# A change to a kernel

A Trainium2 kernel in raw Bass. Each change is traced through the code before it is run; then its result is given, and at the end why.

## The inputs

From the reference program:

~~~python
kernel_name = 'mk_adaln_ffn_d1_seqx_r4_e95f4a'
_drawn_inputs = setup_inputs
def setup_inputs(seed: int=0):
    np.random.seed(seed)
    _w = jnp.asarray
    def _rec_inputs():
        import jax
        import jax.numpy as jnp
        _rk = jax.random.key(seed)
        x = -7.109e-05 + 0.9999 * jax.random.normal(jax.random.fold_in(_rk, 1), (64, 64, 1024), jnp.float32)
        _lenS = 64 - jax.random.randint(jax.random.fold_in(_rk, 7), (64,), 0, max(1, 64 // 4) + 1, jnp.int32)
        _lenS2 = 64 - jax.random.randint(jax.random.fold_in(_rk, 8), (64,), 0, max(1, 64 // 4) + 1, jnp.int32)
        itok_B_0_15 = jax.random.randint(jax.random.fold_in(_rk, 11), (64,), 0, 16, jnp.int32)
        return (x, itok_B_0_15)
    x, itok_B_0_15 = _rec_inputs()
    def _L0_cond_setup():
        import jax, jax.numpy as jnp
        import numpy as np
        B, C, T = (64, 64, 1024)
        S, D = (16, 64)
        key = jax.random.key(seed)
        k1, k2, k3 = jax.random.split(key, 3)
        x = jax.random.normal(k1, (B, C, T), dtype=jnp.float32)
        condition = jax.random.randint(k2, (B,), 0, S, dtype=jnp.int64)
        bound = float(np.sqrt(6.0 / C))
        weights = jax.random.uniform(k3, (S, C, D), dtype=jnp.float32, minval=-bound, maxval=bound)
        return {'x': x, 'condition': condition, 'weights': weights}
    _L0_cond_all = _L0_cond_setup()
    _L0_cond_in = {k: v for k, v in _L0_cond_all.items() if k in ('weights',)}
    del _L0_cond_all
    def _L0_ffn_setup():
        import jax, jax.numpy as jnp
        import numpy as np
        BATCH, SEQ, D = (2, 512, 1024)
        K, TOPK, RANK = (64, 16, 16)
        ALPHA = 32.0
        SCALING = ALPHA / RANK
        key = jax.random.key(seed)
        k1, k2, k3, k4 = jax.random.split(key, 4)
        x = jax.random.normal(k1, (BATCH, SEQ, D), dtype=jnp.float32)
        A = jax.random.normal(k2, (K, RANK, D), dtype=jnp.float32) * 0.02
        B = jax.random.normal(k3, (K, D, RANK), dtype=jnp.float32) * 0.02
        Wr = jax.random.normal(k4, (K, D), dtype=jnp.float32) * 0.02
        return {'x': x, 'A': A, 'B': B, 'Wr': Wr}
    _L0_ffn_all = _L0_ffn_setup()
    _L0_ffn_in = {k: v for k, v in _L0_ffn_all.items() if k in ('A', 'B', 'Wr')}
    del _L0_ffn_all
    return {'x': x, 'itok_B_0_15': itok_B_0_15, 'L0_cond_weights': _L0_cond_in['weights'], 'L0_ffn_A': _L0_ffn_in['A'], 'L0_ffn_B': _L0_ffn_in['B'], 'L0_ffn_Wr': _L0_ffn_in['Wr']}
def setup_inputs(seed=0):
    import zlib
    import numpy as np
    out = dict(_drawn_inputs(seed))
    spreads = {}
    factors = {}
    for name, (base, spread) in spreads.items():
        noise = np.random.default_rng([zlib.crc32(name.encode()), seed]).standard_normal(out[name].shape)
        drawn = base * np.exp(spread * noise) if base else spread * noise
        out[name] = jnp.asarray(drawn.astype(out[name].dtype))
    for name, factor in factors.items():
        out[name] = (out[name] * factor).astype(out[name].dtype)
    return out
~~~

## The kernel

This version passes the check below. Parts that the changes do not touch are left out, as marked.

~~~python
from collections import deque
from contextlib import ExitStack
import concourse.bass as bass
from concourse import mybir
F32 = mybir.dt.float32
F32R = mybir.dt.float32r
I32 = mybir.dt.int32
ALU = mybir.AluOpType
AXIS = mybir.AxisListType
ACT = mybir.ActivationFunctionType
NS = 4
NW = 9
NO = 8
UNITS = 56
WARM = 11
SPREAD = [1, 3, 4, 7, 16, 18, 20, 22]
SENT = -3.4028234663852886e38
TWO = [(), (4, 6), (4, 6), (4, 6)]
LEVEL = (4, 6)
USED = [[*range(28)] + [n for m in range(7) for n in (
    range(56 + 7 * LEVEL.index(m), 63 + 7 * LEVEL.index(m)) if m in TWO[s] else range(28 + 4 * m, 32 + 4 * m))]
    for s in range(NS)]
BASE = [sum(len(u) for u in USED[:s]) for s in range(NS + 1)]
FIRST = ["P2", "P1", "P5", "P3", "P6", "P7", "P4"]
SECOND = ["Q2", "Q1", "Q6", "Q7", "Q4", "Q5", "Q3"]
USES1 = ["y21", "y11", "T1", "y22", "T2", "T3", "T4"]
USES2 = ["G12", "G11", "S2", "S3", "G22", "S1", "S4"]
CHAIN = {"P5", "P3", "P7", "P4", "Q6", "Q7", "Q4", "Q3"}
INTO = {"Q2": (4, 0), "Q1": (4, 0), "Q6": (4, 1), "Q7": (0, 1), "Q4": (0, 0), "Q5": (0, 1), "Q3": (4, 1)}
FORMS = ["b11", "b21", "t2", "t1", "t3", "b22", "t4"]
# ... lines 31 to 33 left out
MADE = [0, 6, 1, 4, 2, 3, 5]
MADE_AT = {4: [16, 17, 20, 21, 22, 23, 24], 6: [0, 2, 4, 6, 12, 13, 15]}
HEAD = [(0, 0, 0), (0, 0, 1), (1, 0, 0), (1, 0, 1), (2, 0, 0), (0, 1, 0), (1, 1, 0), (2, 0, 1), (3, 0, 0), (2, 1, 0),
# ... lines 37 to 40 left out
EARLY, LATE = ((0, 1), (2,), (3,), ()), ((), (0,), (1,), (2, 3))
NONE = ((), (), (), ())
def steps(s, m):
    return 7 if m in TWO[s] else 4
def cond_step(s, m, i):
    step = 4 * m + i
    if s + 1 == NS or i > 3:
        return None
    if s == 0:
        return SPREAD.index(step) if step in SPREAD else None
    return step // 3 if step in range(2, 24, 3) else None
def splits_first(s, m, j):
# ... lines 53 to 66 left out
def splits_second(s, m, c):
    if m == 3 and 4 in TWO[s]:
        return [("G22", k) for k in ((0, 1), (2,), (3,), (4,))[c]]
    if m == 4 and 4 in TWO[s]:
        return [("G22", c + 5)] if c < 2 else [("S1", c - 2)] if c < 6 else []
    if m == 5 and 6 in TWO[s]:
        return [("S4", k) for k in ((0,), (1, 2), (3,), (4,))[c]]
    if m == 6 and 6 in TWO[s]:
        return [("S4", c + 5)] if c < 2 else [("y21", c - 2)] if c < 6 and s + 1 < NS else []
    if m < 6:
        return [(USES2[m + 1], c)]
    return [("y21", c)] if s + 1 < NS else []
def places():
    spare = deque([*range(NO), NO + 4, NO + 5])
    at, before, holder, nth = {}, {}, {}, {}
    def take(name, s, c):
        k = spare.popleft()
        at[name, s, c], before[name, s, c], holder[k] = k, holder.get(k), (name, s, c)
        nth[name, s, c] = len(nth) + 1
    def give(name, s):
        spare.extend(at[name, s, c] for c in range(4))
    for c in range(4):
        take("y21", 0, c)
    for s in range(NS):
        for m in range(7):
            for j in range(4):
                if s == 0 and m >= 5:
                    for k in (NO + 4, NO + 5):
                        if k in spare:
                            spare.remove(k)
# ... lines 97 to 110 left out
        if s == 0:
            spare.extend(range(NO, NO + 4))
    last = {k: [key for key, place in at.items() if place == k and key[1] == 0][-1] for k in (NO + 4, NO + 5)}
    return at, before, nth, last
AT, BEFORE, NTH, LAST_XO = places()
def tile_done(s, m, j):
    return 49 * s + 7 * m + (j + 1 if j < 3 else 7)
def chunk_done(s, m, c):
    return 49 * s + 7 * m + 4 + c
def chunk_done2(s, m, c):
    return 7 * sum(k not in TWO[r] for r in range(s + 1) for k in range(7 if r < s else m)) + 4 + c
def tile_done2(s, m, i):
    return chunk_done2(s, m, 0) - 4 + (i + 1 if i < 3 else 7)
def form_done(s, m, k):
    return 7 * level_before(s, m) + k + 1
def level_before(s, m):
    return sum(len(TWO[r]) for r in range(s)) + TWO[s].index(m)
def split_done(name, s, c):
    m = USES2.index(name) if name in USES2 else 0
    return sum(steps(r, m) for r in range(s)) + c + 1
def outs():
    order = []
    for s in range(NS):
        for m in range(7):
            if m in TWO[s]:
                order += [(s, m, 0, 0), (s, m - 1, 3, 1), *((s, m, i, 0) for i in range(1, 7))]
            elif m + 1 in TWO[s]:
                order += [(s, m, i, r) for i, r in ((0, 0), (1, 0), (0, 1), (1, 1), (2, 0), (3, 0), (2, 1))]
            else:
                order += [(s, m, i, 0) for i in range(4)]
    return {key: n + 1 for n, key in enumerate(order)}
OUTS = outs()
def out_done(s, m, i, r=0):
    return OUTS[s, m, i, r]
def unit_use(n):
    s = max(s for s in range(NS) if BASE[s] <= n)
    return s, USED[s][n - BASE[s]]
def rows_number(s, i, a):
    if s:
        return 16 * s + 2 * i + 2 - a
    return 5 + COND0_ORDER.index((i, a))
def rows_all(s, r, a):
    return 4 if (s, r, a) == (0, 0, 1) else rows_number(s, 4 * r + 3, a)
def f(t):
    return t.bitcast(F32)
def adaln_ffn(nc, x, cond, wts, A, B, Wr, ident, out):
    Wd = nc.dram_tensor("Wd", (UNITS + 14, 128, 1024), F32, kind="Internal").ap()
    xf = x.rearrange("b c t -> (b c) t")
    of = out.rearrange("b c t -> (b c) t")
    with ExitStack() as ctx:
        def sb(name, shape, dt):
            return ctx.enter_context(nc.sbuf_tensor(name, shape, dt))
        def pb(name, shape):
            return ctx.enter_context(nc.psum_tensor(name, shape, F32))
        def sem(name):
            return ctx.enter_context(nc.semaphore(name))
        R = sb("R", [128, 2, 8, 512], F32)
        Cq = sb("Cq", [128, 4, 4, 512], F32)
        Op = sb("Op", [128, NO, 2, 512], F32R)
        Wt = sb("Wt", [128, NW, 2, 512], F32R)
        Q = sb("Q", [128, 8, 1024], F32)
        u = sb("u", [128, 4, 512], F32)
        with nc.sbuf_tensor("BR", [128, 3, 4, 512], F32) as BR:
# ... lines 174 to 176 left out
        with nc.sbuf_tensor("xc", [128, 2, 1024], F32) as xc:
# ... lines 178 to 181 left out
        SG = sb("SG", [128, 2, 512], F32)
        sS = sb("sS", [128, 512], F32)
        G = sb("G", [128, 4, 2, 64], F32)
# ... lines 185 to 195 left out
        S = pb("S", [128, 512])
        T = pb("T", [128, 4, 128])
        p_first, p_second, p_cond, p_two = sem("p_first"), sem("p_second"), sem("p_cond"), sem("p_two")
        p_score, p_sturn, p_gturn = sem("p_score"), sem("p_sturn"), sem("p_gturn")
        a_hi, a_whi, a_rows = sem("a_hi"), sem("a_whi"), sem("a_rows")
        a_prod = {name: sem(f"a_{name}") for name in ("P2", "P1", "P5", "P3")}
        a_s, a_sc, a_exp, a_sg, a_wr = sem("a_s"), sem("a_sc"), sem("a_exp"), sem("a_sg"), sem("a_wr")
        v_lo = {name: sem(f"v_lo_{name}") for name in [*USES1, "y12", *USES2]}
        v_wlo = sem("v_wlo")
        v_prod = {name: sem(f"v_{name}") for name in ("P1", "P6", "P7", "P4")}
        v_t1, v_t2, v_t3, v_t4 = sem("v_t1"), sem("v_t2"), sem("v_t3"), sem("v_t4")
        v_asum = sem("v_asum")
        v_bsum = {name: sem(f"v_{name}") for name in ("T1b", "T2b", "T3b", "T4b")}
        v_gate = [sem(f"v_gate{q}") for q in range(4)]
        v_s1, v_s2, v_s3, v_s4 = sem("v_s1"), sem("v_s2"), sem("v_s3"), sem("v_s4")
        v_two = sem("v_two")
        v_wsum, v_made, a_made = sem("v_wsum"), sem("v_made"), sem("a_made")
        v_out, v_top, v_wbd, v_wr = sem("v_out"), sem("v_top"), sem("v_wbd"), sem("v_wr")
        g_zero = sem("g_zero")
        l_cn, l_id, l_wr = sem("l_cn"), sem("l_id"), sem("l_wr")
        l_x0 = [[sem(f"l_x0{i}{a}") for a in range(2)] for i in range(8)]
        l_x1 = [sem(f"l_x1{n}") for n in range(4)]
        l_an = [[sem(f"l_an{i}{t}") for t in range(2 if i < 4 else 1)] for i in range(8)]
        l_b = [sem(f"l_b{i}") for i in range(4)]
        l_xc = [sem(f"l_xc{i}") for i in range(2)]
        l_w = [sem(f"l_w{i}") for i in range(8)]
        l_q = [sem(f"l_q{i}") for i in range(8)]
        o_q = [sem(f"o_q{i}") for i in range(8)]
        l_t = [sem(f"l_t{i}") for i in range(NW)]
        o_t = [sem(f"o_t{i}") for i in range(NW)]
        o_two = [sem("o_two0"), sem("o_two1")]
        o_made = [sem(f"o_made{i}") for i in range(4)]
        block = ctx.enter_context(nc.Block())
        raws = [BR[:, 0], BR[:, 1], BR[:, 2], u]
        x0 = [raws[i // 2][:, 2 * (i % 2):2 * (i % 2) + 2, :].rearrange("p a b -> p (a b)") for i in range(8)]
        Wa = xc[:, 0, :].rearrange("p (v d) -> p v d", d=64)
        Sw = SG[:, 0, :].rearrange("p (c k) -> p c k", k=64)
        banks = [Cb[:, 0, :], Cb[:, 1, :], S[:, :], T[:, :, :].rearrange("p a n -> p (a n)")]
        def y(k, lo, hi):
            return R[:, k // 2, 4 * (k % 2) + lo:4 * (k % 2) + hi, :]
        def s2_place(s, c):
            return u[:, c, :] if s else R[:, 1, 4 + c, :]
        def part(key, a):
            k = AT[key]
            if key[0] in USES2 and USES2.index(key[0]) in TWO[key[1]]:
                return (Op[:, k, a, :] if k < NO else Ox[:, k - NO, a, :]).rearrange("p (c n) -> p c n", n=256)
            return Op[:, k, a, :] if k < NO else Ox[:, k - NO, a, :] if k < NO + 4 else Xo[:, k - NO - 4, a, :]
        def quarter(block, name):
            c, n = {"b11": (0, 0), "b12": (0, 1), "b21": (1, 0), "b22": (1, 1), "t1": (0, 1), "t2": (0, 0),
                    "t3": (1, 1), "t4": (1, 0)}[name]
            return block[:, 2 * c:2 * c + 2, 256 * n:256 * n + 256]
        def weight2(m, k):
            c, n = [(0, 0), (1, 0), (1, 1), (0, 0), (0, 1), (1, 0), (1, 1)][k]
            return (u if m == 4 else raws[2])[:, 2 * c:2 * c + 2, 256 * n:256 * n + 256]
        def made(m, n):
            if m == 4:
                return raws[1 - n % 4 // 2][:, 2 * (n % 2):2 * (n % 2) + 2, :].rearrange("p a n -> p (a n)")
            return xc[:, n % 2, :]
        def made_before(m):
            return 7 * LEVEL.index(m)
        def stored(m, n):
            return (o_made[n % 4], 16 * (n // 4 + 1)) if m == 4 else (o_made[n % 2], 16 * (n // 2 + 3))
        def made_part(m, n, a):
            return made(m, n)[:, 512 * a:512 * a + 512].rearrange("p (c n) -> p c n", n=256)
        def out2(m, r):
            (tile, half), (t, n) = INTO[SECOND[m]], INTO2[r]
            at = 512 * half + 256 * t
            return Q[:, tile + 2 * n:tile + 2 * n + 2, at:at + 256]
        def places2(m):
            return (Cq[:, 1, :, :], Cq[:, 3, :, :]) if m == 4 else (Cq[:, 2, :, :], u[:, :, :])
        def source(name, s, c):
            if s == 0 and name == "y21":
                return banks[c]
            if name == "S2":
                return s2_place(s, c)
            if name in USES2 and USES2.index(name) in TWO[s]:
                return quarter(places2(USES2.index(name))[FORMS[c][0] == "t"], FORMS[c])
            if name in ("G12", "G22", "G11", "S1", "S3", "S4"):
                return Cq[:, {"G12": 2, "G22": 1, "G11": 3, "S1": 0, "S3": 3, "S4": 2}[name], c, :]
            k = {"y11": 0, "T1": 0, "T2": 0, "y21": 1, "T4": 1, "y12": 2, "T3": 2, "y22": 3}[name]
            return y(k, c, c + 1)[:, 0, :]
        def unit_source(n):
            m, j = n // 4, n % 4
            if m < 7:
                return (Q[:, j, 512:1024], Q[:, j, 0:512], Cq[:, 2, j, :], Q[:, j, 512:1024], Q[:, j, 0:512],
                        Q[:, j + 4, 0:512], Q[:, j + 4, 512:1024])[m]
            return (u[:, j, :], BR[:, 0, j, :], BR[:, 0, j, :], BR[:, 1, j, :], u[:, j, :], BR[:, 0, j, :],
                    BR[:, 2, j, :])[m - 7]
        def w_landed(n):
            return 16 * len([i for i in range(UNITS, n + 1) if i % NW == n % NW])
        def w_used(n):
            s, i = unit_use(n)
            if i >= UNITS:
                return p_two, form_done(s, LEVEL[(i - UNITS) // 7], (i - UNITS) % 7)
            m, j = i // 4, i % 4
            return (p_first, tile_done(s, m, j)) if m < 7 else (p_second, chunk_done2(s, m - 7, j))
        def operand_used(name, s, c):
            if name == "y12":
                return p_score, 7 * s + 4 + c
            if name in USES1:
                return p_first, chunk_done(s, USES1.index(name), c)
            if USES2.index(name) in TWO[s]:
                return p_two, form_done(s, USES2.index(name), c)
            return p_second, chunk_done2(s, USES2.index(name), c)
        def bank_read(s, m, j, second):
            if second and m or not second and not m:
                s, m, second = (s, m - 1, True) if second else (s - 1, 6, True)
            else:
                m, second = (6, False) if second else (m - 1, False)
            if second and m in TWO[s]:
                return v_out, (out_done(s, m, 1), out_done(s, m, 6), out_done(s, m, 5), out_done(s, m - 1, 3, 1))[j]
            if second:
                return v_out, out_done(s, m, j)
            return (v_prod if FIRST[m] in v_prod else a_prod)[FIRST[m]], 4 * s + j + 1
        def an_landed(i, a):
            return (l_an[i][0], 16) if i >= 4 else (l_an[i][a], 32 if (i, a) == (0, 1) else 16)
        def x0_load(e, i, a):
            e.dma_start(x0[i][:, 512 * a:512 * a + 512], xf[128 * i:128 * i + 128, 512 * a:512 * a + 512]
                        ).then_inc(l_x0[i][a], 16)
        def x1_load(e, n):
            lo, b = 2 * (n % 2), n // 2
            e.dma_start(raws[lo // 2].rearrange("p (i a) n -> p i a n", a=2)[:, 0:2, 1, 256 * b:256 * b + 256],
                        xf[128 * lo:128 * lo + 256, 512 + 256 * b:768 + 256 * b].rearrange("(i p) n -> p i n", p=128)
                        ).then_inc(l_x1[n], 16)
        def an_load(e, i, a, n=1):
            e.dma_start(Q[:, i, 512 * a:512 * (a + n)], A[i, :, 512 * a:512 * (a + n)]).then_inc(l_an[i][a], 16)
        @block.sync
        def _(e):
            which_regs = [e.alloc_register(f"w{b}") for b in range(8)]
            loaded = [UNITS]
            def weights_load(used):
                while loaded[0] < BASE[NS] and loaded[0] - NW < used:
                    n = loaded[0]
                    k, had = n % NW, n - NW
                    e.wait_ge(*w_used(had))
                    if had < UNITS:
                        e.wait_ge(o_t[k], 16 * (had // NW + 1))
                    i = unit_use(n)[1]
                    if n < BASE[2] and i < UNITS:
                        e.wait_ge(o_t[i % NW], 16 * (i // NW + 1))
                    elif n < BASE[2]:
                        m, at = LEVEL[(i - UNITS) // 7], MADE.index((i - UNITS) % 7)
                        e.wait_ge(*stored(m, at))
                    e.dma_start(f(Wt[:, k, :, :]).rearrange("p a b -> p (a b)"), Wd[i]).then_inc(l_t[k], 16)
                    loaded[0] += 1
            def unit_store(n):
                e.wait_ge(v_wlo, n + 1)
                e.dma_start(Wd[n], f(Wt[:, n % NW, :, :]).rearrange("p a b -> p (a b)")).then_inc(o_t[n % NW], 16)
            def made_store(m, n):
                e.wait_ge(v_made, made_before(m) + n + 1)
                e.dma_start(Wd[UNITS + 7 * LEVEL.index(m) + MADE[n]], made(m, n)).then_inc(o_made[n % 4 if m == 4 else n % 2], 16)
            def cond_weights(s, half):
                e.load(which_regs, cnd[0:1, 16 * s + 8 * half:16 * s + 8 * half + 8])
                which = [e.snap(r, min_val=0, max_val=15) for r in which_regs]
                for b in range(8):
                    i, h = 4 * half + b // 2, b % 2
                    e.wait_ge(p_cond, rows_number(s - 1, i, 0 if s > 1 or i < 4 else 1))
                    e.dma_start(wbd[64 * h:64 * h + 64, i, 64 * h:64 * h + 64],
                                wts[64 * h:64 * h + 64, bass.ds(which[b], 1), :].rearrange("c a d -> c (a d)")
                                ).then_inc(l_w[i], 16)
            def x_load(s, i):
                k, n = i % 2, 8 * s + i
                if i >= 2:
                    e.wait_ge(p_cond, rows_number(s, i - 2, 0))
                elif s > 1:
                    e.wait_ge(p_cond, rows_number(s - 1, 6 + i, 0))
                    if s == 2:
                        e.wait_ge(*stored(6, 6 - i))
                else:
                    e.wait_ge(*operand_used(*LAST_XO[NO + 4 + k]))
                e.dma_start(xc[:, k, :], xf[128 * n:128 * n + 128, :]).then_inc(l_xc[k], 16)
            def q_load(s, i):
                n = 8 * s + i
                e.dma_start(Q[:, i, :], xf[128 * n:128 * n + 128, :]).then_inc(l_q[i], 16)
            def q_store(s, i, lo, hi):
                n = 8 * s + i
                e.dma_start(of[128 * n:128 * n + 128, lo:hi], Q[:, i, lo:hi]).then_inc(o_q[i], 16)
            e.dma_start(cnd[:, :], cond.rearrange("(a b) -> a b", a=1)).then_inc(l_cn, 16)
            x1_load(e, 0)
            x1_load(e, 2)
            e.dma_start(Q[0:64, 0, 512:1024], A[0, 0:64, 512:1024]).then_inc(l_an[0][1], 16)
            an_load(e, 1, 1)
            x0_load(e, 1, 0)
            e.dma_start(SG[:, 0, :], Wr).then_inc(l_wr, 16)
            x0_load(e, 3, 0)
            an_load(e, 4, 0, 2)
            x0_load(e, 4, 0)
            x0_load(e, 5, 0)
            an_load(e, 6, 0, 2)
            x0_load(e, 6, 0)
            x0_load(e, 7, 0)
            an_load(e, 3, 0)
            an_load(e, 7, 0, 2)
            e.dma_start(idn[:, :], ident[:, :]).then_inc(l_id, 16)
            for i in range(4, 8):
                x0_load(e, i, 1)
            for n in range(4):
                unit_store(n)
            e.wait_ge(l_cn, 16)
            e.wait_ge(g_zero, 2)
            for s in range(NS):
                more = s + 1 < NS
                for m in range(7):
                    for j in range(4):
                        step = 4 * m + j
                        weights_load(BASE[s] + step)
                        if s == 1 and step - 1 in MADE_AT[6]:
                            made_store(6, MADE_AT[6].index(step - 1))
                        if s == 0 and 6 <= step < 10:
                            q = 9 - step
                            e.wait_ge(a_rows, max(rows_all(0, q // 2, 0), rows_all(0, q // 2, 1)))
                            e.dma_start(raws[q].rearrange("p a b -> p (a b)"),
                                        B[(1, 1, 0, 0)[q], (0, 1, 1, 0)[q]]).then_inc(l_b[q], 16)
                        if s and 8 <= step < 16:
                            if step < 12:
                                e.wait_ge(o_q[step - 8], 16 * s)
# ... lines 412 to 417 left out
                        if s == 0 and 16 <= step < 20:
                            e.wait_ge(v_wlo, 17 + j)
                            q_load(0, j)
                        if s == 0 and 24 <= step < 28:
                            e.wait_ge(v_wlo, 25 + j)
                            q_load(0, 4 + j)
                        if more and step in (16, 20):
# ... lines 425 to 429 left out
                for m, name in enumerate(SECOND):
                    for i in range(steps(s, m)):
                        step = 4 * m + i
                        weights_load(BASE[s] + USED[s].index(UNITS + 7 * LEVEL.index(m) + i if m in TWO[s] else 28 + 4 * m))
                        if s == 0 and step - 1 in MADE_AT[4]:
                            made_store(4, MADE_AT[4].index(step - 1))
                        if s == 0 and m < 6:
                            unit_store(32 + step)
# ... lines 438 to 441 left out
                        if s and i == 2 and m < 6 and m not in TWO[s]:
                            weights_load(BASE[s] + USED[s].index(28 + 4 * m) + 4)
                        if m == 6 and m in TWO[s]:
                            if i in (1, 5, 6):
# ... lines 446 to 458 left out
        def _(e):
            e.memset(sS[:, :], 0.0).then_inc(g_zero, 1)
            e.memset(wbd[:, :, :], 0.0).then_inc(g_zero, 1)
        @block.tensor
        def _(e):
            def cond_half(s, src, i, a):
                v = rows_number(s, i, a)
                b = (v + 1) % 2
                e.wait_ge(a_rows, v - 2 if v > 6 else v - 4)
                for c in range(4):
                    t = e.matmul(Cb[:, b, 128 * c:128 * c + 128], src[:, 512 * a + 128 * c:512 * a + 128 * c + 128],
                                 wbd[:, i, :], start=True, stop=True)
                t.then_inc(p_cond, 1)
            def first(s, m, j):
                fresh = FIRST[m] not in CHAIN
# ... lines 474 to 479 left out
                else:
                    e.wait_ge(v_wlo, n + 1)
                for c in range(4):
                    if j == 0:
# ... lines 484 to 490 left out
            def head():
                for n, (c, a, z) in enumerate(HEAD):
                    if a:
                        e.wait_ge(v_wlo, 1)
                    else:
                        e.wait_ge(a_whi, 1)
# ... lines 497 to 503 left out
            def second(s, m, i):
                fresh = SECOND[m] not in CHAIN
                e.wait_ge(*bank_read(s, m, i, True))
                for c in range(4):
                    n = BASE[s] + USED[s].index(28 + 4 * m + c)
                    k = n % NW
                    if i == 0:
# ... lines 511 to 513 left out
                        else:
                            e.wait_ge(v_wlo, n + 1)
                    for a, z in ((0, 0), (0, 1), (1, 0)):
                        t = e.matmul(Pb[:, i, :], part((USES2[m], s, c), a)[:, 128 * i:128 * i + 128], Wt[:, k, z, :],
# ... lines 518 to 521 left out
            def two(s, m, k):
                n = BASE[s] + USED[s].index(UNITS + 7 * LEVEL.index(m) + k)
                at = n % NW
                e.wait_ge(v_lo[USES2[m]], split_done(USES2[m], s, k))
# ... lines 526 to 541 left out
            def score(name, s, a, begin):
                for c in range(4):
                    e.wait_ge(v_lo[name], 4 * s + c + 1)
                    for z in (1, 0):
                        t = e.matmul(S[:, :], WrT[:, 4 * a + c, :], part((name, s, c), z),
                                     start=begin and (c, z) == (0, 1), stop=not begin and (c, z) == (3, 0))
                    if name == "y12" or c == 3:
                        t.then_inc(p_score, 1)
# ... lines 550 to 552 left out
            for c in range(4):
                for i in range(4):
# ... lines 555 to 558 left out
                    t = e.matmul(banks[c][:, 128 * i:128 * i + 128], x0[i][:, 512 + 128 * c:640 + 128 * c],
                                 wbd[:, i, :], start=True, stop=True)
                t.then_inc(p_cond, 1)
            for s in range(NS):
                more = s + 1 < NS
# ... lines 564 to 578 left out
                        if (m, j) == (3, 0):
                            e.wait_ge(a_s, 2 * s + 1)
                            score("y22", s, 1, True)
                        if (m, j) == (3, 0 if s else 1):
                            score("y12", s, 0, False)
                        if (m, j) in ((1, 1), (3, 1 if s else 2)):
                            h = 2 * s + (m == 3)
                            e.wait_ge(a_s, h + 1)
                            if h:
                                e.wait_ge(a_sg, h)
                            else:
                                e.wait_ge(a_rows, 4)
                                e.wait_ge(l_id, 16)
                            for i in range(4):
                                t = e.transpose(T[:, i, :], sS[:, 128 * i:128 * i + 128], idn[:, :])
                            t.then_inc(p_sturn, 1)
                        if (m, j) in ((2, 3), (4, 3) if s else (5, 0)):
                            h = 2 * s + (m > 3)
                            e.wait_ge(v_top, 10 * h + 10)
                            for i in range(4):
                                t = e.transpose(T[:, i, :], G[:, i, :, :].rearrange("p a k -> p (a k)"), idn[:, :])
                            t.then_inc(p_gturn, 1)
                        if s == 0:
                            for i, a in COND0.get(4 * m + j, ()):
                                if i >= 4 and a == 0:
                                    e.wait_ge(v_wbd, 2 * i + 2)
                                e.wait_ge(l_x0[i][a], 16)
                                cond_half(0, x0[i], i, a)
                for m in range(7):
                    for i in range(steps(s, m)):
                        step = 4 * m + i
                        if m in TWO[s]:
                            two(s, m, i)
                        else:
                            second(s, m, i)
                        k = cond_step(s, m, i)
                        if k is not None:
                            e.wait_ge(l_w[k], 32 * (s + 1))
                            e.wait_ge(l_xc[k % 2], 16 * (4 * s + k // 2 + 1 + (k % 2 == 0)))
                            for a in (1, 0):
                                cond_half(s + 1, xc[:, k % 2, :], k, a)
        @block.scalar
        def _(e):
            def place_free(key):
                if BEFORE[key]:
                    e.wait_ge(*operand_used(*BEFORE[key]))
                elif AT[key] == NO + 4:
                    e.wait_ge(v_wbd, 16)
                elif NO <= AT[key] < NO + 4:
                    e.wait_ge(v_wlo, UNITS)
                    for n in range(3, 7):
                        e.wait_ge(*stored(4, n))
            def hi(name, s, c):
                e.copy(part((name, s, c), 0), source(name, s, c)).then_inc(a_hi, 1)
            def made_hi(m, n):
                if n >= (4 if m == 4 else 2):
                    e.wait_ge(*stored(m, n - (4 if m == 4 else 2)))
                elif m == 6:
                    e.wait_ge(p_cond, rows_number(1, 6 + n, 0))
                else:
                    e.wait_ge(v_wlo, 48 if n < 2 else 52)
                if n > 2:
                    e.wait_ge(v_wsum, 4 * LEVEL.index(m) + n - 2)
                e.copy(made_part(m, n, 0).bitcast(F32R), weight2(m, MADE[n])).then_inc(a_made, 1)
            def unit_hi(n):
                if n >= NW:
                    e.wait_ge(*w_used(n - NW))
                    e.wait_ge(o_t[n % NW], 16 * (n // NW))
                e.copy(Wt[:, n % NW, 0, :], unit_source(n)).then_inc(a_whi, 1)
            def cond_copy(s, i, a):
                v = rows_number(s, i, a)
                e.wait_ge(p_cond, v)
                if s:
                    e.wait_ge(v_lo["T4"], 4 * s)
                    if s == 1 and i >= 4:
                        e.wait_ge(v_s4, 4)
                e.copy(R[:, i // 4, 4 * a:4 * a + 4, 128 * (i % 4):128 * (i % 4) + 128],
                       Cb[:, (v + 1) % 2, :].rearrange("p (c n) -> p c n", n=128)).then_inc(a_rows, 1)
            def hi_first(name, s, c):
                place_free((name, s, c))
                if name == "y11":
                    e.wait_ge(a_rows, rows_all(s, 0, 0))
                elif name == "T1":
                    e.wait_ge(v_t1, s + 1)
                elif name == "y22":
                    e.wait_ge(a_rows, rows_all(s, 1, 1))
                elif name == "y12":
                    e.wait_ge(a_rows, rows_all(s, 1, 0))
                elif name == "T2":
                    e.wait_ge(v_t2, 4 * s + c + 1)
                elif name == "T3":
                    e.wait_ge(v_t3, s + 1)
                elif name == "T4":
                    e.wait_ge(v_t4, s + 2 if s else 1 + c // 2)
                elif name == "G12":
                    e.wait_ge(v_gate[2], 4 * s + c + 1)
                hi(name, s, c)
            def hi_second(name, s, c):
                place_free((name, s, c))
                if name == "y21":
                    e.wait_ge(a_rows, rows_all(s, 0, 1))
                elif name == "G11":
                    e.wait_ge(v_gate[3], 4 * s + c + 1)
                elif name == "S2":
                    e.wait_ge(v_s2, 4 * s + c + 1)
# ... lines 684 to 687 left out
                elif name == "G22":
                    e.wait_ge(v_two, 4 * level_before(s, 4) + SUMS2.index(FORMS[c]) + 1)
                elif name == "S1":
                    e.wait_ge(v_s1, 4 * s + c + 1)
                elif name == "S4" and (6 not in TWO[s] or FORMS[c][0] == "b"):
                    e.wait_ge(v_s4, 4 * s + 4 if s else c + 1)
                elif name == "S4":
                    e.wait_ge(v_two, 4 * level_before(s, 6) + SUMS2.index(FORMS[c]) + 1)
                hi(name, s, c)
            e.dma_start(Wa, wts).then_inc(l_xc[0], 16)
# ... lines 698 to 710 left out
            for c in range(4):
                place_free(("y21", 0, c))
                e.wait_ge(p_cond, c + 1)
                hi("y21", 0, c)
                if c == 1:
# ... lines 716 to 729 left out
            for s in range(NS):
                more = s + 1 < NS
                for m, name in enumerate(FIRST):
                    for j in range(4):
                        if s == 0:
# ... lines 735 to 741 left out
                            unit_hi(n)
                        for key in splits_first(s, m, j):
                            hi_first(key[0], s, key[1])
                        if s == 1 and 4 * m + j in MADE_AT[6]:
                            made_hi(6, MADE_AT[6].index(4 * m + j))
                        if (m, j) in ((1, 3), (3, 3) if s else (4, 0)):
                            h = 2 * s + (m > 1)
# ... lines 749 to 774 left out
                        if name in a_prod and (s == 0 or j % 2):
# ... lines 776 to 779 left out
                            elif name == "P3":
                                e.wait_ge(v_wlo, 9 + j)
                                e.wait_ge(v_asum, 4 * j + 3)
                            e.copy(Cq[:, {"P2": 1, "P1": 0, "P5": 3, "P3": 2}[name], j + 1 - n:j + 1, :],
# ... lines 784 to 787 left out
                for m in range(7):
                    for i in range(steps(s, m)):
# ... lines 790 to 804 left out
                        if s == 0 and step in MADE_AT[4]:
                            made_hi(4, MADE_AT[4].index(step))
                        for name, c in splits_second(s, m, i):
                            hi_second(name, s + (name == "y21"), c)
# ... lines 809 to 813 left out
        def _(e):
            def add(to, one, two, on, op=ALU.add, n=1):
                e.tensor_tensor(to, one, two, op).then_inc(on, n)
            def lo(name, s, c):
                e.wait_ge(a_hi, NTH[name, s, c])
                add(part((name, s, c), 1), source(name, s, c), f(part((name, s, c), 0)), v_lo[name], ALU.subtract)
            def made_lo(m, n):
                e.wait_ge(a_made, made_before(m) + n + 1)
                add(made_part(m, n, 1).bitcast(F32R), weight2(m, MADE[n]), made_part(m, n, 0), v_made, ALU.subtract)
                a11, a12, a21, a22 = weight2(m, 0), weight2(m, 1), weight2(m, 4), weight2(m, 6)
                if n == 1:
                    if m == 6:
                        e.wait_ge(v_wlo, UNITS)
                    add(a21, a11, a21, v_wsum, ALU.subtract)
                elif n == 2:
                    e.wait_ge(v_made, made_before(m) + 3)
                    e.wait_ge(v_wsum, 4 * LEVEL.index(m) + 1)
                    add(a22, a22, a21, v_wsum, ALU.subtract)
                    e.wait_ge(v_wsum, 4 * LEVEL.index(m) + 2)
                    add(a11, a22, a11, v_wsum)
                elif n == 3:
# ... lines 835 to 854 left out
                    add(quarter(to, "t4"), quarter(b, "b21"), quarter(to, "t2"), v_two, ALU.subtract)
            def unit_lo(n):
                e.wait_ge(a_whi, n + 1)
                add(Wt[:, n % NW, 1, :], unit_source(n), f(Wt[:, n % NW, 0, :]), v_wlo, ALU.subtract)
            def sum_t1(s):
                e.wait_ge(v_lo["y11"], 4 * s + 4)
                e.wait_ge(a_rows, rows_all(s, 1, 0))
                add(y(0, 0, 4), y(2, 0, 4), y(0, 0, 4), v_t1, ALU.subtract)
            def sum_t2(s, c):
                e.wait_ge(v_lo["T1"], 4 * s + c + 1)
                e.wait_ge(a_rows, rows_all(s, 1, 1))
                add(y(0, c, c + 1), y(3, c, c + 1), y(0, c, c + 1), v_t2, ALU.subtract)
            def sum_t3(s):
                e.wait_ge(v_lo["y12"], 4 * s + 4)
                add(y(2, 0, 4), y(3, 0, 4), y(2, 0, 4), v_t3, ALU.subtract)
            def sum_t4(s, lo, hi):
                e.wait_ge(v_t2, 4 * s + hi)
                add(y(1, lo, hi), y(1, lo, hi), y(0, lo, hi), v_t4, ALU.subtract)
            def sums_a(j):
                A11, A12, A21, S1 = Q[:, j, 0:512], Q[:, j, 512:], Q[:, j + 4, 0:512], Cq[:, 2, j, :]
                e.wait_ge(*an_landed(4 + j, 0))
                add(S1, A21, Q[:, j + 4, 512:], v_asum)
                e.wait_ge(v_asum, 4 * j + 1)
                e.wait_ge(*an_landed(j, 0))
                add(A21, A11, A21, v_asum, ALU.subtract)
                e.wait_ge(v_asum, 4 * j + 2)
                e.wait_ge(v_wlo, 5 + j)
                add(A11, S1, A11, v_asum, ALU.subtract)
                e.wait_ge(v_asum, 4 * j + 3)
                e.wait_ge(v_wlo, 1 + j)
                add(A12, A12, A11, v_asum, ALU.subtract)
            def gated(s, q, j, h):
                if q == 1:
                    e.wait_ge(v_prod["P1"], 4 * s + j + 1)
                elif q == 2:
                    e.wait_ge(v_prod["P6"], 4 * s + j + 1)
                elif q == 3:
                    e.wait_ge(v_prod["P7"], 4 * s + j + 1)
                else:
                    e.wait_ge(v_prod["P4"], 4 * s + j + 1)
                e.wait_ge(a_sg, 2 * s + h + 1)
                add(Cq[:, q, j, :], Cq[:, q, j, :], SG[:, h, :], v_gate[q], ALU.mult)
            def sum_s2(s, c):
                e.wait_ge(v_gate[0], 4 * s + c + 1)
                e.wait_ge(v_gate[3], 4 * s + c + 1)
                if s == 0:
                    e.wait_ge(v_t3, 1)
                elif s == 1:
                    e.wait_ge(v_made, 7)
                else:
                    e.wait_ge(v_lo["S4"], split_done("S4", s - 1, 6))
                add(s2_place(s, c), Cq[:, 0, c, :], Cq[:, 3, c, :], v_s2, ALU.subtract)
            def cond_first(half):
                e.load(first_regs, cnd[0:1, 8 * half:8 * half + 8])
                which = [e.snap(r, min_val=0, max_val=15) for r in first_regs]
                for b in range(8):
                    i, h = 4 * half + b // 2, b % 2
                    if (half, b) == (0, 0):
                        e.wait_ge(l_xc[0], 16)
                        e.wait_ge(g_zero, 2)
                    e.tensor_copy(wbd[64 * h:64 * h + 64, i, 64 * h:64 * h + 64],
                                  Wa[64 * h:64 * h + 64, bass.ds(which[b], 1), :].rearrange("c a d -> c (a d)")
                                  ).then_inc(v_wbd, 1)
            def top_a(h):
                e.wait_ge(a_sc, h + 1)
                add(sc[:, :, :], T[:, :, 0:64], sc[:, :, :], v_top)
                e.wait_ge(v_top, 10 * h + 1)
                for i in range(4):
                    t = e.max(m1[:, i, :], sc[:, i, :])
                t.then_inc(v_top, 1)
                e.wait_ge(v_top, 10 * h + 2)
                e.tensor_scalar(nm[:, :], m1[:, :, 0], -1.0, None, ALU.mult).then_inc(v_top, 1)
            def top_b(h):
                for i in range(4):
                    t = e.match_replace(s4[:, i, :], m1[:, i, :], sc[:, i, :], SENT)
                t.then_inc(v_top, 1)
                e.wait_ge(v_top, 10 * h + 4)
                for i in range(4):
                    t = e.max(m2[:, i, :], s4[:, i, :])
                t.then_inc(v_top, 1)
                e.wait_ge(v_top, 10 * h + 5)
                for i in range(4):
                    t = e.match_replace(s4[:, i, :], m2[:, i, :], s4[:, i, :], SENT)
                t.then_inc(v_top, 1)
            def top_c(h):
                e.wait_ge(v_top, 10 * h + 6)
                e.wait_ge(a_exp, h + 1)
                e.scalar_tensor_tensor(out=Ex, in0=s4[:, :, :], scalar=SENT, in1=Ex, op0=ALU.is_equal, op1=ALU.mult
                                       ).then_inc(v_top, 1)
                e.wait_ge(v_top, 10 * h + 7)
                e.tensor_reduce(den[:, :], Ex, AXIS.X, ALU.add).then_inc(v_top, 1)
                e.wait_ge(v_top, 10 * h + 8)
                e.reciprocal(den[:, :], den[:, :]).then_inc(v_top, 1)
                e.wait_ge(v_top, 10 * h + 9)
                for a in (1, 0):
                    t = e.scalar_tensor_tensor(
                        out=G[:, :, a, :], in0=Ex, scalar=2.0,
# ... lines 952 to 1019 left out
            for s in range(NS):
                for m in range(7):
                    for j in range(4):
# ... lines 1023 to 1031 left out
                        if s == 1 and 4 * m + j in MADE_AT[6]:
                            made_lo(6, MADE_AT[6].index(4 * m + j))
                        if m == 0 and j == 3:
                            if s:
# ... lines 1036 to 1078 left out
                for m in range(7):
                    for c in range(steps(s, m)):
# ... lines 1081 to 1087 left out
                        if s == 0 and step in MADE_AT[4]:
                            made_lo(4, MADE_AT[4].index(step))
                        if s == 0 and m < 6:
                            unit_lo(32 + step)
                            if m == 2:
                                e.wait_ge(v_wlo, 29 + c)
                                e.wait_ge(v_bsum["T2b"], c + 1)
                                add(u[:, c, :], u[:, c, :], BR[:, 0, c, :], v_bsum["T4b"], ALU.subtract)
                            if step in (3, 4, 5, 6):
                                n = step - 3
                                e.wait_ge(v_wlo, 33 + n)
                                e.wait_ge(v_bsum["T3b"], 1 + n // 2)
                                add(BR[:, 0, n, :], BR[:, 0, n, :], BR[:, 1, n, :], v_bsum["T2b"])
                            elif step in (15, 16, 17, 18):
                                n = step - 15
                                e.wait_ge(v_wlo, 37 + n)
                                e.wait_ge(v_bsum["T4b"], n + 1)
                                add(BR[:, 0, n, :], BR[:, 2, n, :], BR[:, 0, n, :], v_bsum["T1b"], ALU.subtract)
# ... lines 1106 to 1141 left out
def kernel(x, itok_B_0_15, L0_cond_weights, L0_ffn_A, L0_ffn_B, L0_ffn_Wr):
# ... lines 1143 to 1154 left out
    for name, a in given.items():
        a = np.ascontiguousarray(a)
        arrays[f"in_{name}"] = a
        args.append(nc.dram_tensor(f"in_{name}", a.shape, mybir.dt.from_np(a.dtype), kind="ExternalInput").ap())
    args.append(nc.dram_tensor("out_0", (64, 64, 1024), F32, kind="ExternalOutput").ap())
# ... lines 1160 to 1163 left out
~~~

## The check

Each version is built for the chip and then run in the instruction-level simulator with its race detector on. The run must end, and the outputs must be finite and agree with the reference within bounds. A version can fail by a data race, a semaphore race, a deadlock, NaN or inf, wrong values, a read of memory that it has not written, or a refusal by the build. The simulator fills memory that was never written with NaN and refuses most reads of bytes that still belong to an earlier tile.

## Change 1, to the kernel above

~~~diff
--- before.py
+++ after.py
@@ -250,11 +250,13 @@
         def made(m, n):
             if m == 4:
                 return raws[1 - n % 4 // 2][:, 2 * (n % 2):2 * (n % 2) + 2, :].rearrange("p a n -> p (a n)")
+            if n % 4 > 1:
+                return u[:, 2 * (n % 2):2 * (n % 2) + 2, :].rearrange("p a n -> p (a n)")
             return xc[:, n % 2, :]
         def made_before(m):
             return 7 * LEVEL.index(m)
         def stored(m, n):
-            return (o_made[n % 4], 16 * (n // 4 + 1)) if m == 4 else (o_made[n % 2], 16 * (n // 2 + 3))
+            return o_made[n % 4], 16 * (n // 4 + 1 + (0 if m == 4 else 1 if n % 4 == 3 else 2))
         def made_part(m, n, a):
             return made(m, n)[:, 512 * a:512 * a + 512].rearrange("p (c n) -> p c n", n=256)
         def out2(m, r):
@@ -343,7 +345,7 @@
                 e.dma_start(Wd[n], f(Wt[:, n % NW, :, :]).rearrange("p a b -> p (a b)")).then_inc(o_t[n % NW], 16)
             def made_store(m, n):
                 e.wait_ge(v_made, made_before(m) + n + 1)
-                e.dma_start(Wd[UNITS + 7 * LEVEL.index(m) + MADE[n]], made(m, n)).then_inc(o_made[n % 4 if m == 4 else n % 2], 16)
+                e.dma_start(Wd[UNITS + 7 * LEVEL.index(m) + MADE[n]], made(m, n)).then_inc(o_made[n % 4], 16)
             def cond_weights(s, half):
                 e.load(which_regs, cnd[0:1, 16 * s + 8 * half:16 * s + 8 * half + 8])
                 which = [e.snap(r, min_val=0, max_val=15) for r in which_regs]
@@ -360,7 +362,7 @@
                 elif s > 1:
                     e.wait_ge(p_cond, rows_number(s - 1, 6 + i, 0))
                     if s == 2:
-                        e.wait_ge(*stored(6, 6 - i))
+                        e.wait_ge(*stored(6, 4 + i))
                 else:
                     e.wait_ge(*operand_used(*LAST_XO[NO + 4 + k]))
                 e.dma_start(xc[:, k, :], xf[128 * n:128 * n + 128, :]).then_inc(l_xc[k], 16)
@@ -631,8 +633,10 @@
             def hi(name, s, c):
                 e.copy(part((name, s, c), 0), source(name, s, c)).then_inc(a_hi, 1)
             def made_hi(m, n):
-                if n >= (4 if m == 4 else 2):
-                    e.wait_ge(*stored(m, n - (4 if m == 4 else 2)))
+                if n >= 4:
+                    e.wait_ge(*stored(m, n - 4))
+                elif m == 6 and n > 1:
+                    e.wait_ge(v_made, 7)
                 elif m == 6:
                     e.wait_ge(p_cond, rows_number(1, 6 + n, 0))
                 else:
@@ -900,7 +904,7 @@
                 if s == 0:
                     e.wait_ge(v_t3, 1)
                 elif s == 1:
-                    e.wait_ge(v_made, 7)
+                    e.wait_ge(*stored(6, 6 if c < 2 else 3))
                 else:
                     e.wait_ge(v_lo["S4"], split_done("S4", s - 1, 6))
                 add(s2_place(s, c), Cq[:, 0, c, :], Cq[:, 3, c, :], v_s2, ALU.subtract)
~~~

### Trace

1. The hunks in diff order.
   - `made(m, n)`: for m == 6 and n % 4 > 1 the staging moves from `xc` to a half of `u`.
   - `stored`: m == 6 now counts on `o_made[n % 4]`, with offset 1 for n % 4 == 3, else 2.
   - `made_store`: increments `o_made[n % 4]` for both levels.
   - `x_load`, s == 2: waits `stored(6, 4 + i)` instead of `stored(6, 6 - i)`.
   - `made_hi`: reuse distance is 4 for both; m == 6 with n 2 or 3 waits `v_made` 7.
   - `sum_s2`, s == 1: waits `stored(6, 6)` for c < 2 and `stored(6, 3)` for c of 2 and 3, instead of `v_made` 7.

2. Places. For m == 6: n=0 → `xc[:, 0]`, n=1 → `xc[:, 1]`, n=2 → `u[:, 0:2]`, n=3 → `u[:, 2:4]`, n=4 → `xc[:, 0]`, n=5 → `xc[:, 1]`, n=6 → `u[:, 0:2]`. The slice `u[:, 2 * (n % 2):2 * (n % 2) + 2, :]` flattens to 1024 F32 per partition, as `xc[:, k, :]` does. `raws[3]` is `u`, and `x0` already flattens its halves this way. `made_part` then cuts 512 elements and its callers bitcast the output to F32R. All operands are SBUF and 4-byte, and no allocation changes. The shape is legal.

3. Do the counts in `stored` match the stores? Level 4 stores n = 0..6: `o_made[0]` gets n=0,4 (32), `[1]` n=1,5 (32), `[2]` n=2,6 (32), `[3]` n=3 only (16). Level 6 then adds:
   - `[0]`: n=0 to 48, n=4 to 64; formula 16*(0+1+2)=48 and 16*(1+1+2)=64.
   - `[1]`: n=1 to 48, n=5 to 64; same formula.
   - `[2]`: n=2 to 48, n=6 to 64; same formula.
   - `[3]`: n=3 to 32; formula 16*(0+1+1)=32.
   
   Each value is the full sum of the increments issued up to that store, and the odd offset 1 belongs to `[3]`, which had one level 4 store. The m == 4 branch still gives n // 4 + 1. Counts agree.

4. Can two stores in flight on one semaphore satisfy each other's wait? The Trainium skill's DMA page warns of exactly that sharing. Within level 6, `made_hi` n=4,5,6 waits `stored(6, n - 4)` before writing, and the store follows `a_made` and `v_made`, so n=0/4, 1/5 and 2/6 are never both in flight.
   Across levels, (6, 2) now follows (4, 6) on `[2]`, and (6, 3) follows (4, 3) on `[3]`. `weights_load` later waits `stored(4, 3)` = 16, which (6, 3) could also feed. The ordering available is `place_free` on ScalarE: the first use of a place in NO..NO+3 waits `stored(4, n)` for n 3 to 6, the last store of each of the four semaphores.

5. Does that wait come before `made_hi(6, 2)` at step 4? `places` releases NO..NO+3 at the end of s == 0. Xo places were dropped from s == 0, m >= 5, leaving eight Op places. If at that point y21 holds four and the four of S4 are returned, y11 takes those during m=0 and T1 takes the released four from m=1. The loop calls `hi_first` before `made_hi` at the same step, so T1's first split at step 4 would wait first. Lines 53 to 66 and 97 to 110, which fix the exact step, are left out. The earlier level 6 stores n=0 and n=1 keep their semaphores and their values 48, so the new pairs sit later in the same ScalarE stream than those pairs. Nothing printed shows an unordered pair; a small doubt stays.

6. Is `u` free when `made_hi(6, 2)` and `(6, 3)` write it at s=1 steps 4 and 6? Earlier users in s == 0 include:
   - `unit_source` m-7 = 0 and 4, i.e. units 28..31 and 44..47. `made_hi(4, 0)` waits `v_wlo` 48 on the same ScalarE stream, so VectorE finished reading; ScalarE's own reads precede.
   - `add(u[:, c, :], ...)` for T4b at m=2 comes before units 44..47 are made from it.
   - `weight2(4, k)` reads and the four `v_wsum` sums. `made_hi(4, 6)` waits `v_wsum` 4, and `v_made` 7 counts all seven level 4 `made_lo` additions.
   
   `s2_place(0, c)` is in `R`, and `places2(6)` is used only where 6 is in `TWO[s]`, so from s=1's second half. `made(4, n)` lives in `raws[0]` and `raws[1]`, so pending level 4 stores do not read `u`. The new wait closes this.

7. Does dropping `stored(6, 0)` and `stored(6, 1)` for n=2,3 lose an ordering of sources? The input is `weight2(6, k)` in `raws[2]`, not a staging slot. MADE[2] = 1 is read raw; MADE[3] = 4 is changed by the first sum, and `made_hi` n=3 still waits `v_wsum` 4+1 = 5. `made_lo` still waits `a_made` before subtracting and before its sums. Lines 835 to 854 are left out but keep the same semaphores. Nothing is lost.

8. `xc` reuse. n=0 and n=1 keep `p_cond` `rows_number(1, 6 + n, 0)`. n=4 and n=5 wait `stored(6, 0)` and `stored(6, 1)`. The last store from `xc[:, 0]` is now n=4 and from `xc[:, 1]` n=5; `x_load(2, i)` waits `stored(6, 4 + i)`, 64 on `o_made[i]`. Each half matches its last reader.

9. `u` at the far end. n=6 at step 15 waits `stored(6, 2)` = 48 on `o_made[2]`, so `u[:, 0:2]` is overwritten after its store. `sum_s2(1, c)` writes `u[:, c, :]`: c=0,1 overlap n=2 and 6, covered by `stored(6, 6)` = 64; c=2,3 overlap n=3, covered by `stored(6, 3)` = 32. The old `v_made` 7 is implied, since (6, 3) was written only after it.

10. Can the new waits lock? `made_store(6, 6)` is issued by sync at step 16 and needs `v_made` 14, from `made_lo` at step 15. `sum_s2(1, c)` needs `v_gate[0]`, hence P4, the last product, drained after step 24. VectorE has passed step 15 by then. `made_hi(6, 4)` at step 12 needs the store issued at sync step 1; n=5 at step 13 needs step 3; n=6 at step 15 needs step 5. `x_load(2, 0)` formerly needed n=6, stored later than n=4, so its new wait is met sooner; `x_load(2, 1)` likewise needs n=5, where n=5 was needed before. No cycle.

11. Do loads of the made weights still find the data? For n < `BASE[2]`, `weights_load` waits `stored(m, at)` with `at = MADE.index(...)`, using the new counts of step 3; later samples follow those waits on sync. `Wd` indices are unchanged.

12. The riskiest new access is `made_hi(6, 2)` writing `u[:, 0:2]`, closed by `e.wait_ge(v_made, 7)`; its far side is closed by `stored(6, 6)` in `sum_s2`. The residual doubt is the semaphore sharing between levels on `o_made[2]` and `o_made[3]`, a possible semaphore race resting on left-out lines. The forecast is a pass.

Verdict before the run: it passes the check (chance of passing: 85 in 100).

### Result

The version failed with a semaphore race.

~~~text
SemaphoreRace: Activation (I-6268) waits for semaphore $251 o_made1 >= 32, which can be met by SP (I-420) (incremented it to 32) and also by SP (I-459) (incremented it to 48): on hardware the wait may pass after either.
~~~

## Trying a fix

The message sets Activation's wait `o_made1 >= 32` against SP increments to 32 and 48. Level 4 stores n=1 and 5 make 16 and 32; level 6 store n=1 makes 48. `place_free` asks for 32 as `stored(4, 5)`. Before the change, `made_hi(6, 2)` and `made_hi(6, 3)` waited `stored(6, 0)` and `stored(6, 1)`, 48 on `o_made0` and on this semaphore; those waits moved away to `v_made` 7. Where the first Ox split falls rests on left-out lines; likely it depended on one of those waits. The same exposure exists for (6, 0), (6, 2) and (6, 3). A repair must keep level 6 increments off level 4's semaphores. `l_x0[4..7][1]` each finish at 16 early and can serve, without allocating more semaphores.

~~~diff
--- before.py
+++ after.py
@@ -257,5 +257,5 @@
             return 7 * LEVEL.index(m)
         def stored(m, n):
-            return o_made[n % 4], 16 * (n // 4 + 1 + (0 if m == 4 else 1 if n % 4 == 3 else 2))
+            return (o_made[n % 4], 16 * (n // 4 + 1)) if m == 4 else (l_x0[4 + n % 4][1], 16 * (n // 4 + 2))
         def made_part(m, n, a):
             return made(m, n)[:, 512 * a:512 * a + 512].rearrange("p (c n) -> p c n", n=256)
@@ -346,5 +346,5 @@
             def made_store(m, n):
                 e.wait_ge(v_made, made_before(m) + n + 1)
-                e.dma_start(Wd[UNITS + 7 * LEVEL.index(m) + MADE[n]], made(m, n)).then_inc(o_made[n % 4], 16)
+                e.dma_start(Wd[UNITS + 7 * LEVEL.index(m) + MADE[n]], made(m, n)).then_inc(o_made[n % 4] if m == 4 else l_x0[4 + n % 4][1], 16)
             def cond_weights(s, half):
                 e.load(which_regs, cnd[0:1, 16 * s + 8 * half:16 * s + 8 * half + 8])
~~~

After the load's 16, level 6 stores reach 32 for n=0 to 3 and 48 for n=4 to 6, as `stored` now asks. TensorE's waits for 16 precede its `p_cond` increments, on which `made_hi(6, 0)` depends, so the reuse is ordered. Each later store follows the earlier one through `made_hi`. The remaining risk is a left-out direct use of these semaphores, or a fault in the `u` staging that the race hid; both look small. Chance of passing: 86 in 100.

The patched version passed the check.

The pass confirms that keeping level 6 stores off `o_made` removes the race; the patched version was not run on a chip. It cures the fault and gives up neither the `u` staging nor the reuse distance of 4. The message names only the pair on `o_made1`, and no run tested (6, 0), (6, 2) and (6, 3) singly, so "The same exposure exists" is not shown for them. "A repair must keep level 6 increments off level 4's semaphores" is too strict: a ScalarE wait for `stored(4, 5)` before `made_hi(6, 1)` would also order the increment of store (6, 1) after the wait. That the first `Ox` split "likely" depended on a removed wait is a guess at left-out lines.

## Why change 1 failed

In the printed ScalarE code, that wait is `stored(4, 5)` in `place_free`. A wait for at least a count is safe from an increment that it did not count when that increment is ordered after the wait, or after the increments that it counted. Before the change `made_hi(6, 2)` and `made_hi(6, 3)` waited for stores of level 6; `v_made` 7 orders no store.

The DMA page's rule for two DMAs sharing a semaphore applies: parts of store (6, 1) may fill the count while (4, 5) still reads its staging, which `place_free`'s wait guards. No printed wait orders them, so on a chip that wait could pass too early; this was not run.

The trace in hindsight. Step 7 erred: "Does dropping `stored(6, 0)` and `stored(6, 1)` for n=2,3 lose an ordering of sources?" ended in "Nothing is lost." It tested source data only, not what the 48 waits gave ScalarE's later `stored(4, 4)` and `stored(4, 5)`.

Step 4 paired (4, 6) with (6, 2) and (4, 3) with (6, 3), but left out (4, 4) with (6, 0) and (4, 5) with (6, 1), which share `o_made[0]` and `o_made[1]`. Step 5 set those two aside because the new pairs "sit later"; yet `MADE_AT[6]` puts n = 1 at step 2, before its own estimate of step 4 for the `Ox` wait, so that estimate already exposed an unsettled wait for 32. The estimate was wrong as well: up to `made_hi(6, 2)` at step 4 ScalarE's waits are the same in the kernel before the change, which passed, so the first `Ox` wait must come after `made_hi(6, 2)` at step 4. Listing each `o_made` increment against `place_free`'s four waits would have shown it.

The doubt in steps 4 and 12 about `o_made[2]` and `o_made[3]` does not hold in the patched version: level 6 stores no longer increment any `o_made` semaphore.

To carry over. When a change drops, moves or replaces a wait on a semaphore, check every later, lower wait on that semaphore by the same engine: the old wait may have been what ordered it after the newer increments.
